# Cross-block prefetch of weights and embedding tiles in the recommender MLP kernel, with an earlier gram, fewer relocation DMAs and a peeled last block

A Trainium2 kernel in raw Bass, reviewed for correctness before it was run.

## The reference

~~~python
import numpy as np
import jax
import jax.numpy as jnp
def _softmax(x, axis=-1):
    return jax.nn.softmax(x, axis=axis)
def _gelu(x):
    return jax.nn.gelu(x, approximate=True)
def _silu(x):
    return jax.nn.silu(x)
def _sigmoid(x):
    return jax.nn.sigmoid(x)
def _layernorm(x, axis=-1, eps=1e-05):
    m = jnp.mean(x, axis=axis, keepdims=True)
    v = jnp.var(x, axis=axis, keepdims=True)
    return (x - m) / jnp.sqrt(v + eps)
def _scatter_add(tgt, idx, src, axis=0):
    return tgt.at[idx].add(src)
def _segment_sum(src, seg, n):
    return jax.ops.segment_sum(src, seg, n)
kernel_name = 'mk_rec_standalone_d1_rec_r8_79e6eb'
def setup_inputs(seed: int=0):
    np.random.seed(seed)
    _w = jnp.asarray
    def _rec_inputs():
        import jax
        import jax.numpy as jnp
        _rk = jax.random.key(seed)
        r_x = jax.random.randint(jax.random.fold_in(_rk, 1), (1024, 32), 0, 1000, jnp.int32)
        return r_x
    r_x = _rec_inputs()
    def _L0_rec_setup():
        import jax, jax.numpy as jnp
        import numpy as np
        F = 32
        V = 1000
        D = 64
        B = 1024
        P = F * (F - 1) // 2
        IN = F * D + P
        H1, H2, OUT = (1024, 512, 1000)
        key = jax.random.key(seed)
        ks = jax.random.split(key, 8)
        x = jax.random.randint(ks[0], (B, F), 0, V)
        emb_tables = jax.random.normal(ks[1], (F, V, D), dtype=jnp.float32) * 0.05
        W1 = jax.random.normal(ks[2], (IN, H1), dtype=jnp.float32) * (1.0 / np.sqrt(IN))
        b1 = jnp.zeros((H1,), dtype=jnp.float32)
        W2 = jax.random.normal(ks[3], (H1, H2), dtype=jnp.float32) * (1.0 / np.sqrt(H1))
        b2 = jnp.zeros((H2,), dtype=jnp.float32)
        W3 = jax.random.normal(ks[4], (H2, OUT), dtype=jnp.float32) * (1.0 / np.sqrt(H2))
        b3 = jnp.zeros((OUT,), dtype=jnp.float32)
        return {'x': x, 'emb_tables': emb_tables, 'W1': W1, 'b1': b1, 'W2': W2, 'b2': b2, 'W3': W3, 'b3': b3}
    _L0_rec_all = _L0_rec_setup()
    _L0_rec_in = {k: v for k, v in _L0_rec_all.items() if k in ('emb_tables', 'W1', 'b1', 'W2', 'b2', 'W3', 'b3')}
    del _L0_rec_all
    return {'r_x': r_x, 'L0_rec_emb_tables': _L0_rec_in['emb_tables'], 'L0_rec_W1': _L0_rec_in['W1'], 'L0_rec_b1': _L0_rec_in['b1'], 'L0_rec_W2': _L0_rec_in['W2'], 'L0_rec_b2': _L0_rec_in['b2'], 'L0_rec_W3': _L0_rec_in['W3'], 'L0_rec_b3': _L0_rec_in['b3']}
def reference(r_x, L0_rec_emb_tables, L0_rec_W1, L0_rec_b1, L0_rec_W2, L0_rec_b2, L0_rec_W3, L0_rec_b3):
    import jax
    import jax.numpy as jnp
    def _L0_rec_ref(x, emb_tables, W1, b1, W2, b2, W3, b3):
        import jax, jax.numpy as jnp
        import numpy as np
        F = 32
        V = 1000
        D = 64
        B = 1024
        P = F * (F - 1) // 2
        IN = F * D + P
        H1, H2, OUT = (1024, 512, 1000)
        e = emb_tables[jnp.arange(F)[None, :], x]
        gram = jnp.einsum('bid,bjd->bij', e, e)
        iu, ju = jnp.triu_indices(F, k=1)
        cross = gram[:, iu, ju]
        h = jnp.concatenate([e.reshape(B, F * D), cross], axis=1)
        h = jax.nn.relu(h @ W1 + b1)
        h = jax.nn.relu(h @ W2 + b2)
        logits = h @ W3 + b3
        return jax.nn.sigmoid(logits)
    y = _L0_rec_ref(r_x, L0_rec_emb_tables, L0_rec_W1, L0_rec_b1, L0_rec_W2, L0_rec_b2, L0_rec_W3, L0_rec_b3)
    return y
_drawn_inputs = setup_inputs
def setup_inputs(seed=0):
    import zlib
    import numpy as np
    out = dict(_drawn_inputs(seed))
    spreads = {'L0_rec_b1': (0.0, 0.384), 'L0_rec_b2': (0.0, 0.312), 'L0_rec_b3': (0.0, 0.1)}
    factors = {'L0_rec_emb_tables': 5.513, 'L0_rec_W1': 5.502}
    for name, (base, spread) in spreads.items():
        noise = np.random.default_rng([zlib.crc32(name.encode()), seed]).standard_normal(out[name].shape)
        drawn = base * np.exp(spread * noise) if base else spread * noise
        out[name] = jnp.asarray(drawn.astype(out[name].dtype))
    for name, factor in factors.items():
        out[name] = (out[name] * factor).astype(out[name].dtype)
    return out
~~~

## The kernel before

This version passed the check below.

~~~python
import concourse.bass as bass
from concourse import mybir
from contextlib import ExitStack
P = 128
B, F, V, D = 1024, 32, 1000, 64
H1, H2, OUT = 1024, 512, 1000
NB = 256
BLOCKS = B // NB
BT = NB // P
KT = F * D // P
QB = NB // 4
GJ = QB // 4
CROSS = 4
GROW = F + F // 2
OT = 125
RESIDENT = 12
RAWS = 4
RING = 4
def recsys_kernel(nc, x, tables, w1, b1, w2, b2, w3, b3, ident_in, out):
    fp32, fp32r, i32 = mybir.dt.float32, mybir.dt.float32r, mybir.dt.int32
    ALU = mybir.AluOpType
    ACT = mybir.ActivationFunctionType
    EMB = [("emb", k) for k in range(KT)]
    L2 = [("l2", k) for k in range(4)]
    PAIR = [("pair", k) for k in range(CROSS)]
    L3 = [("l3", k) for k in range(4)]
    FIRST, BODY, LAST = EMB + PAIR, EMB + L2 + PAIR + L3, L2 + L3
    GRAM_AFTER = KT - 2
    def first_seq(n):
        return len(BODY) * n + (len(FIRST) - len(BODY))
    def streamed(steps):
        return [s for s in steps if not (s[0] == "emb" and s[1] < RESIDENT)]
    assert len(FIRST) % RING == 0 and len(BODY) % RING == 0
    assert len(streamed(FIRST)) % RAWS == 0 and len(streamed(BODY)) % RAWS == 0
    def is_start(base):
        return isinstance(base, int) and base == 0
    def raw_uses(n):
        per_body, per_first = (len(streamed(x)) // RAWS for x in (BODY, FIRST))
        return per_body * n + (per_first - per_body)
    gd = nc.dram_tensor("gram_scratch", [F, GROW, NB], fp32, kind="Internal").ap()
    ctx = ExitStack()
    with ctx:
        def sb(name, shape, dt):
            return ctx.enter_context(nc.sbuf_tensor(name, shape, dt))
        def pb(name, shape, dt):
            return ctx.enter_context(nc.psum_tensor(name, shape, dt))
        def sem(name):
            return ctx.enter_context(nc.semaphore(name))
        xi = sb("xi", [P, BLOCKS, BT, F], i32)
        offs = sb("offs", [P, BT, F], i32)
        idx = sb("idx", [P, BT, F], i32)
        ident = sb("ident", [P, P], fp32)
        b1s = sb("b1s", [P, H1 // P], fp32)
        b2s = sb("b2s", [P, H2 // P], fp32)
        b3s = sb("b3s", [OT, OUT // OT], fp32)
        emb = sb("emb", [P, KT, BT, 2 * D], fp32)
        xhi = sb("xhi", [P, RING, NB], fp32r)
        xlo = sb("xlo", [P, RING, NB], fp32r)
        z = sb("z", [P, QB, 4, F], fp32)
        dg = sb("dg", [P, F, QB], fp32)
        gc = sb("gc", [P, CROSS, NB], fp32)
        gchi = sb("gchi", [P, CROSS, NB], fp32r)
        gclo = sb("gclo", [P, CROSS, NB], fp32r)
        h1hi = sb("h1hi", [P, H1 // P, NB], fp32r)
        h1lo = sb("h1lo", [P, H1 // P, NB], fp32r)
        h2hi = sb("h2hi", [P, H2 // P, NB], fp32r)
        h2lo = sb("h2lo", [P, H2 // P, NB], fp32r)
        res = sb("res", [OT, 2, 2 * NB], fp32)
        wres = sb("wres", [P, RESIDENT, H1], fp32)
        wraw = sb("wraw", [P, RAWS, H1], fp32)
        whi = sb("whi", [P, RING, H1], fp32r)
        wlo = sb("wlo", [P, RING, H1], fp32r)
        h1p = pb("h1p", [P, 4, 512], fp32)
        tgp = pb("tgp", [P, 2, 512], fp32)
        l2p = pb("l2p", [P, 2, 512], fp32)
        s_const = sem("s_const")
        s_x = sem("s_x")
        s_offs = sem("s_offs")
        s_idx = sem("s_idx")
        s_slot = sem("s_slot")
        s_emb = [sem(f"s_emb{k}") for k in range(KT)]
        s_res = [sem(f"s_res{k}") for k in range(RESIDENT)]
        s_raw = [sem(f"s_raw{k}") for k in range(RAWS)]
        s_whi = sem("s_whi")
        s_wlo = sem("s_wlo")
        s_used = sem("s_used")
        s_t = sem("s_t")
        s_xhi = sem("s_xhi")
        s_xlo = sem("s_xlo")
        s_gram = sem("s_gram")
        s_dga = sem("s_dga")
        s_dgv = sem("s_dgv")
        s_gdw = sem("s_gdw")
        s_gc = sem("s_gc")
        s_gchi = sem("s_gchi")
        s_gclo = sem("s_gclo")
        s_h1r = sem("s_h1r")
        s_h1hi = sem("s_h1hi")
        s_h1lo = sem("s_h1lo")
        s_h2r = sem("s_h2r")
        s_h2hi = sem("s_h2hi")
        s_h2lo = sem("s_h2lo")
        s_sig = sem("s_sig")
        s_out = [sem(f"s_out{k}") for k in range(2)]
        s_resfree = sem("s_resfree")
        block = ctx.enter_context(nc.Block())
        def raw_chunk(kind, k, r):
            if kind == "emb" and k < RESIDENT:
                return wres[:, k, :]
            return wraw[:, r % RAWS, 0:OUT if kind == "l3" else H1]
        def chunk_in_dram(kind, k):
            if kind == "emb":
                return w1[k]
            if kind == "pair":
                return w1[KT + k]
            return w2[k] if kind == "l2" else w3[k]
        @block.sync
        def _(sp):
            sp.dma_start(xi[:], x.rearrange("(n t s) f -> s n t f", t=BT, s=P)).then_inc(s_x, 16)
            sp.dma_start(ident[:], ident_in).then_inc(s_const, 16)
            sp.dma_start(b1s[:], b1).then_inc(s_const, 16)
            sp.dma_start(b2s[:], b2).then_inc(s_const, 16)
            sp.dma_start(b3s[:], b3).then_inc(s_const, 16)
            for k in range(RESIDENT):
                sp.dma_start(wres[:, k, :], w1[k]).then_inc(s_res[k], 16)
            def stream(steps, which, base):
                at = [u for u, step in enumerate(steps) if step in streamed(steps)]
                for r in which:
                    kind, k = steps[at[r]]
                    if r >= RAWS:
                        sp.wait_ge(s_wlo, base + at[r - RAWS] + 1)
                    elif not is_start(base):
                        sp.wait_ge(s_wlo, base - RAWS + r + 1)
                    sp.dma_start(wraw[:, r % RAWS, 0:OUT if kind == "l3" else H1],
                                 chunk_in_dram(kind, k)).then_inc(s_raw[r % RAWS], 16)
            def relocate(n):
                sp.wait_ge(s_dga, GJ // 2 * n + GJ // 2)
                sp.wait_ge(s_dgv, GJ // 2 * n + GJ // 2)
                for c in range(4):
                    sp.dma_start(gd[:, 0:F, QB * c:QB * (c + 1)],
                                 dg[F * c:F * (c + 1), :, :]).then_inc(s_gdw, 16)
                    sp.dma_start(gd[F // 2:F, F:GROW, QB * c:QB * (c + 1)],
                                 dg[F * c + F // 2:F * (c + 1), 0:F // 2, :]).then_inc(s_gdw, 16)
                sp.wait_ge(s_gdw, 128 * n + 128)
                for shift in range(1, F // 2 + 1):
                    t, kk = divmod(shift - 1, 4)
                    src = bass.AP(tensor=gd.tensor, offset=shift * NB,
                                  ap=[[(GROW + 1) * NB, F], [1, NB]])
                    sp.dma_start(gc[F * kk:F * (kk + 1), t, :], src).then_inc(s_gc, 16)
            sp.sem_inc(s_resfree, 1)
            stream(FIRST, range(len(streamed(FIRST))), 0)
            relocate(0)
            with sp.Fori(1, BLOCKS) as n:
                stream(BODY, range(2 * RAWS + 1), first_seq(n))
                sp.wait_ge(s_gclo, n)
                relocate(n)
                stream(BODY, range(2 * RAWS + 1, len(streamed(BODY))), first_seq(n))
                for j in range(2):
                    sp.wait_ge(s_out[j], 32 * n)
                sp.sem_inc(s_resfree, 1)
            stream(LAST, range(len(LAST)), first_seq(BLOCKS))
        @block.gpsimd
        def _(pool):
            nc.gpsimd.iota(offs[:], [[0, BT], [V, F]], base=0, channel_multiplier=0).then_inc(s_offs, 1)
            pool.wait_ge(s_x, 16)
            pool.wait_ge(s_offs, 1)
            def gather(n, later):
                for k in range(KT):
                    if later:
                        pool.wait_ge(s_t, KT * (n - 1) + k + 1)
                        pool.sem_inc(s_slot, 1)
                    for t in range(BT):
                        for f in range(2):
                            nc.gpsimd.indirect_dma_start(
                                emb[:, k, t, f * D:(f + 1) * D], None, tables,
                                bass.IndirectOffsetOnAxis(ap=idx[:, t, 2 * k + f:2 * k + f + 1], axis=0),
                            ).then_inc(s_emb[k], 16)
            nc.gpsimd.tensor_tensor(idx[:], xi[:, 0], offs[:], ALU.add).then_inc(s_idx, 1)
            pool.wait_ge(s_idx, 1)
            gather(0, False)
            with pool.Fori(1, BLOCKS) as n:
                for k in range(KT):
                    pool.wait_ge(s_emb[k], 32 * BT * n)
                nc.gpsimd.tensor_tensor(idx[:], xi[:, bass.ds(n, 1)].rearrange("p n t f -> p (n t) f"),
                                        offs[:], ALU.add).then_inc(s_idx, 1)
                pool.wait_ge(s_idx, n + 1)
                pool.sem_inc(s_slot, 1)
                gather(n, True)
        @block.scalar
        def _(act):
            act.wait_ge(s_const, 64)
            def weight_hi(steps, u, base, used):
                if u >= len(steps):
                    return
                kind, k = steps[u]
                r = sum(s in streamed(steps) for s in steps[:u])
                if kind == "emb" and k < RESIDENT:
                    act.wait_ge(s_res[k], 16)
                else:
                    act.wait_ge(s_raw[r % RAWS], 16 * (used + r // RAWS + 1))
                if u >= RING or not is_start(base):
                    act.wait_ge(s_used, base + u - RING + 1)
                src = raw_chunk(kind, k, r)
                nc.scalar.copy(whi[:, u % RING, 0:src.shape[1]], src).then_inc(s_whi, 1)
            def embedding_hi(n, k):
                if k >= KT:
                    return
                act.wait_ge(s_t, KT * n + k + 1)
                nc.scalar.copy(xhi[:, k % RING, :], tgp[:, k % 2, 0:NB])
                nc.scalar.copy(z[0:D, :, :, 2 * k].rearrange("d q c -> d c q"),
                               tgp[0:D, k % 2, 0:NB].rearrange("d (c q) -> d c q", c=4)).then_inc(s_xhi, 1)
            def gram_copies(n, later):
                if later:
                    act.wait_ge(s_gdw, 128 * n)
                for g in range(0, GJ, 2):
                    act.wait_ge(s_gram, GJ * n + g + 1)
                    for c in range(4):
                        last = nc.scalar.copy(
                            dg[F * c:F * (c + 1), :, 4 * g:4 * g + 4].rearrange("p j q -> p q j"),
                            tgp[F * c:F * (c + 1), g % 2, :].rearrange(
                                "p (q j) -> p q j", q=4)[:, :, F * c:F * (c + 1)])
                    last.then_inc(s_dga, 1)
            def pairs_hi(n):
                act.wait_ge(s_gc, 256 * n + 256)
                nc.scalar.copy(gchi[:], gc[:]).then_inc(s_gchi, 1)
            def layer(n, banks, src, dst, bias, done, relued, written, per_block):
                act.wait_ge(s_used, done)
                for j in banks:
                    for i in range(2):
                        last = nc.scalar.activation(src[:, j, NB * i:NB * (i + 1)],
                                                    src[:, j, NB * i:NB * (i + 1)], ACT.Relu,
                                                    bias=bias[:, 2 * j + i:2 * j + i + 1])
                    last.then_inc(relued, 1)
                for j in banks:
                    act.wait_ge(relued, per_block * n + j + 1)
                    nc.scalar.copy(dst[:, 2 * j:2 * j + 2, :],
                                   src[:, j, :].rearrange("p (i b) -> p i b", i=2)).then_inc(written, 1)
            def outputs(m, j, done):
                act.wait_ge(s_used, done)
                if j >= 2:
                    act.wait_ge(s_out[j % 2], 32 * m + 16)
                elif j == 0:
                    act.wait_ge(s_resfree, m + 1)
                for i in range(2):
                    last = nc.scalar.activation(res[:, j % 2, NB * i:NB * (i + 1)],
                                                l2p[0:OT, j % 2, NB * i:NB * (i + 1)], ACT.Sigmoid,
                                                bias=b3s[:, 2 * j + i:2 * j + i + 1])
                last.then_inc(s_sig, 1)
                act.wait_ge(s_sig, 4 * m + j + 1)
                act.dma_start(out.rearrange("(t p) b -> p t b", p=OT)[:, 2 * j:2 * j + 2, bass.ds(m * NB, NB)],
                              res[:, j % 2, :].rearrange("p (i b) -> p i b", i=2)).then_inc(s_out[j % 2], 16)
            def run(steps, n, m, base, used):
                for u in range(3):
                    weight_hi(steps, u, base, used)
                    if steps[u][0] == "emb" and u < 2:
                        embedding_hi(n, u)
                for u, (kind, k) in enumerate(steps):
                    if kind == "emb":
                        embedding_hi(n, k + 2)
                    weight_hi(steps, u + 3, base, used)
                    if kind == "emb" and k == GRAM_AFTER - 1:
                        gram_copies(n, not is_start(base))
                    if kind == "l2" and k == 1:
                        layer(m, [0], l2p, h2hi, b2s, base + u + 1, s_h2r, s_h2hi, 2)
                    if kind == "l2" and k == 3:
                        layer(m, [1], l2p, h2hi, b2s, base + u + 1, s_h2r, s_h2hi, 2)
                    if (kind, k) in (("l2", 2), ("emb", KT - 1)) and n is not None and (
                            kind == "l2" or len(steps) == len(FIRST)):
                        pairs_hi(n)
                    if kind == "pair" and k == CROSS - 1:
                        layer(n, range(4), h1p, h1hi, b1s, base + u + 1, s_h1r, s_h1hi, 4)
                    if kind == "l3":
                        outputs(m, k, base + u + 1)
            run(FIRST, 0, None, 0, 0)
            with act.Fori(1, BLOCKS) as n:
                run(BODY, n, n - 1, first_seq(n), raw_uses(n))
            run(LAST, None, BLOCKS - 1, first_seq(BLOCKS), raw_uses(BLOCKS))
            for j in range(2):
                act.wait_ge(s_out[j], 32 * BLOCKS)
        @block.vector
        def _(dve):
            nc.vector.memset(z[D:P], 0.0)
            def weight_lo(steps, u, base):
                if u >= len(steps):
                    return
                r = sum(s in streamed(steps) for s in steps[:u])
                src = raw_chunk(*steps[u], r)
                w = src.shape[1]
                dve.wait_ge(s_whi, base + u + 1)
                nc.vector.tensor_tensor(wlo[:, u % RING, 0:w], src, whi[:, u % RING, 0:w].bitcast(fp32),
                                        ALU.subtract).then_inc(s_wlo, 1)
            def embedding_lo(n, k):
                if k >= KT:
                    return
                dve.wait_ge(s_xhi, KT * n + k + 1)
                nc.vector.tensor_tensor(xlo[:, k % RING, :], tgp[:, k % 2, 0:NB],
                                        xhi[:, k % RING, :].bitcast(fp32), ALU.subtract)
                nc.vector.tensor_copy(z[0:D, :, :, 2 * k + 1].rearrange("d q c -> d c q"),
                                      tgp[D:P, k % 2, 0:NB].rearrange("d (c q) -> d c q", c=4)).then_inc(s_xlo, 1)
            def gram_copies(n, later):
                if later:
                    dve.wait_ge(s_gdw, 128 * n)
                for g in range(1, GJ, 2):
                    dve.wait_ge(s_gram, GJ * n + g + 1)
                    for c in range(4):
                        last = nc.vector.tensor_copy(
                            dg[F * c:F * (c + 1), :, 4 * g:4 * g + 4].rearrange("p j q -> p q j"),
                            tgp[F * c:F * (c + 1), g % 2, :].rearrange(
                                "p (q j) -> p q j", q=4)[:, :, F * c:F * (c + 1)])
                    last.then_inc(s_dgv, 1)
            def pairs_lo(n):
                dve.wait_ge(s_gchi, n + 1)
                nc.vector.tensor_tensor(gclo[:], gc[:], gchi[:].bitcast(fp32), ALU.subtract).then_inc(s_gclo, 1)
            def layer_lo(n, banks, src, hi, lo, hi_written, lo_written, per_block):
                for j in banks:
                    dve.wait_ge(hi_written, per_block * n + j + 1)
                    nc.vector.tensor_tensor(lo[:, 2 * j:2 * j + 2, :],
                                            src[:, j, :].rearrange("p (i b) -> p i b", i=2),
                                            hi[:, 2 * j:2 * j + 2, :].bitcast(fp32),
                                            ALU.subtract).then_inc(lo_written, 1)
            def run(steps, n, m, base):
                for u in range(3):
                    weight_lo(steps, u, base)
                    if steps[u][0] == "emb" and u < 2:
                        embedding_lo(n, u)
                for u, (kind, k) in enumerate(steps):
                    if kind == "emb":
                        embedding_lo(n, k + 2)
                    weight_lo(steps, u + 3, base)
                    if kind == "emb" and k == GRAM_AFTER - 1:
                        gram_copies(n, not is_start(base))
                    if kind == "l2" and k == 1:
                        layer_lo(m, [0], l2p, h2hi, h2lo, s_h2hi, s_h2lo, 2)
                    if kind == "l2" and k == 3:
                        layer_lo(m, [1], l2p, h2hi, h2lo, s_h2hi, s_h2lo, 2)
                    if (kind, k) in (("l2", 2), ("emb", KT - 1)) and n is not None and (
                            kind == "l2" or len(steps) == len(FIRST)):
                        pairs_lo(n)
                    if kind == "pair" and k == CROSS - 1:
                        layer_lo(n, range(4), h1p, h1hi, h1lo, s_h1hi, s_h1lo, 4)
            run(FIRST, 0, None, 0)
            with dve.Fori(1, BLOCKS) as n:
                run(BODY, n, n - 1, first_seq(n))
            run(LAST, None, BLOCKS - 1, first_seq(BLOCKS))
        @block.tensor
        def _(pe):
            pe.wait_ge(s_const, 64)
            def three(dst, slot, cols, hi, lo, start, stop):
                nc.tensor.matmul(dst, whi[:, slot, cols], hi, start=start, stop=False, skip_group_check=True)
                nc.tensor.matmul(dst, whi[:, slot, cols], lo, start=False, stop=False, skip_group_check=True)
                return nc.tensor.matmul(dst, wlo[:, slot, cols], hi, start=False, stop=stop,
                                        skip_group_check=True)
            def transposes(n, k, later):
                if k >= KT:
                    return
                pe.wait_ge(s_emb[k], 32 * BT * (n + 1))
                if k >= 2:
                    pe.wait_ge(s_xlo, KT * n + k - 1)
                elif later:
                    pe.wait_ge(s_dga, GJ // 2 * n)
                    pe.wait_ge(s_dgv, GJ // 2 * n)
                for t in range(BT):
                    last = nc.tensor.transpose(tgp[:, k % 2, P * t:P * (t + 1)], emb[:, k, t, :], ident[:])
                last.then_inc(s_t, 1)
            def gram(n):
                pe.wait_ge(s_xhi, KT * n + KT)
                pe.wait_ge(s_xlo, KT * n + KT)
                for g in range(GJ):
                    if g >= 2:
                        pe.wait_ge(s_dgv if g % 2 else s_dga, GJ // 2 * n + g // 2)
                    for i in range(4):
                        zq = z[:, 4 * g + i, :, :].rearrange("d c f -> d (c f)")
                        last = nc.tensor.matmul(tgp[:, g % 2, P * i:P * (i + 1)], zq, zq, start=True, stop=True)
                    last.then_inc(s_gram, 1)
            def run(steps, n, m, base):
                if steps[0][0] == "emb":
                    transposes(n, 0, not is_start(base))
                    transposes(n, 1, not is_start(base))
                for u, (kind, k) in enumerate(steps):
                    if kind == "emb":
                        if k == GRAM_AFTER:
                            gram(n)
                        transposes(n, k + 2, not is_start(base))
                    pe.wait_ge(s_wlo, base + u + 1)
                    {"emb": layer1, "pair": layer1, "l2": layer2, "l3": layer3}[kind](
                        kind, k, u % RING, m if kind in ("l2", "l3") else n, base).then_inc(s_used, 1)
            def layer1(kind, k, slot, n, base):
                if kind == "emb":
                    pe.wait_ge(s_xlo, KT * n + k + 1)
                    hi, lo = xhi[:, k % RING, :], xlo[:, k % RING, :]
                else:
                    if k == 0:
                        pe.wait_ge(s_gclo, n + 1)
                    hi, lo = gchi[:, k, :], gclo[:, k, :]
                first, final = (kind, k) == EMB[0], (kind, k) == PAIR[-1]
                for j in range(H1 // P):
                    if first and not is_start(base) and j % 2 == 0:
                        pe.wait_ge(s_h1lo, 4 * (n - 1) + j // 2 + 1)
                    last = three(h1p[:, j // 2, NB * (j % 2):NB * (j % 2 + 1)], slot,
                                 slice(P * j, P * (j + 1)), hi, lo, first and j % 2 == 0, final)
                return last
            def layer2(kind, k, slot, m, base):
                bank, half = k // 2, k % 2
                if k == 0:
                    pe.wait_ge(s_h1lo, 4 * m + 4)
                for c in range(4):
                    for i in range(2):
                        last = three(l2p[:, bank, NB * i:NB * (i + 1)], slot,
                                     slice(2 * P * c + P * i, 2 * P * c + P * (i + 1)),
                                     h1hi[:, 4 * half + c, :], h1lo[:, 4 * half + c, :],
                                     (half, c, i) == (0, 0, 0), (half, c) == (1, 3))
                return last
            def layer3(kind, k, slot, m, base):
                if k == 0:
                    pe.wait_ge(s_h2lo, 2 * m + 2)
                if k >= 2:
                    pe.wait_ge(s_sig, 4 * m + k - 1)
                for c in range(H2 // P):
                    for i in range(2):
                        last = three(l2p[0:OT, k % 2, NB * i:NB * (i + 1)], slot,
                                     slice(2 * OT * c + OT * i, 2 * OT * c + OT * (i + 1)),
                                     h2hi[:, c, :], h2lo[:, c, :], (c, i) == (0, 0), c == 3)
                return last
            run(FIRST, 0, None, 0)
            with pe.Fori(1, BLOCKS) as n:
                run(BODY, n, n - 1, first_seq(n))
            run(LAST, None, BLOCKS - 1, first_seq(BLOCKS))
def pair_rows():
    import numpy as np
    rows = np.full((CROSS, P), -1)
    for t in range(CROSS):
        for kk in range(4):
            shift = 4 * t + kk + 1
            for i in range(F if shift < F // 2 else F // 2):
                a, b = sorted((i, (i + shift) % F))
                rows[t, F * kk + i] = F * D + a * F - a * (a + 1) // 2 + b - a - 1
    return rows
def kernel(r_x, L0_rec_emb_tables, L0_rec_W1, L0_rec_b1, L0_rec_W2, L0_rec_b2, L0_rec_W3, L0_rec_b3):
    import numpy as np
    import concourse.bacc as bacc
    from concourse import mybir as mb
    from concourse.bass_utils import run_bass_kernel_spmd
    w1_in = np.asarray(L0_rec_W1)
    rows = pair_rows()
    w_pair = np.zeros((CROSS * P, H1), w1_in.dtype)
    w_pair[rows.ravel() >= 0] = w1_in[rows[rows >= 0]]
    w1 = np.concatenate([w1_in[:F * D], w_pair]).reshape(KT + CROSS, P, H1)
    w2 = np.asarray(L0_rec_W2).reshape(2, 4, P, 2, 2 * P).transpose(3, 0, 2, 1, 4).reshape(4, P, 8 * P)
    w3 = np.asarray(L0_rec_W3).reshape(4, P, 4, 2 * OT).transpose(2, 1, 0, 3).reshape(4, P, 8 * OT)
    arrays = {
        "x": np.asarray(r_x),
        "tables": np.asarray(L0_rec_emb_tables).reshape(F * V, D),
        "w1": w1,
        "b1": np.asarray(L0_rec_b1).reshape(H1 // P, P).T,
        "w2": w2,
        "b2": np.asarray(L0_rec_b2).reshape(H2 // P, P).T,
        "w3": w3,
        "b3": np.asarray(L0_rec_b3).reshape(OUT // OT, OT).T,
        "ident": np.eye(P, dtype=np.float32),
    }
    nc = bacc.Bacc("TRN2", target_bir_lowering=False, num_devices=1)
    args = [nc.dram_tensor(k + "_dram", v.shape, mb.dt.from_np(v.dtype), kind="ExternalInput").ap()
            for k, v in arrays.items()]
    out = nc.dram_tensor("out_dram", (OUT, B), mb.dt.float32, kind="ExternalOutput").ap()
    recsys_kernel(nc, *args, out)
    r = run_bass_kernel_spmd(nc, [{k + "_dram": np.ascontiguousarray(v) for k, v in arrays.items()}], core_ids=[0])
    return np.ascontiguousarray(np.asarray(r.results[0]["out_dram"]).T)
~~~

## The change

The change keeps the tensor engine fed across block boundaries. The last steps of one block now prepare the next block's first three weight chunks and first two embedding tiles, and the last looped block is peeled so that it can prefetch for the closing layer-2/layer-3 pass. The embedding ring grows to eight slots so that all tiles are transposed early and the gram starts at step 11, paid for by fewer resident weights. Pair relocation becomes four wide DMAs per block with a matching row order, the `z` clear is split up, startup loads are paced behind the gathers, and `s_resfree` gives way to a primed `s_out`.

~~~diff
--- before.py
+++ after.py
@@ -12,11 +12,12 @@
 GJ = QB // 4
 CROSS = 4
 GROW = F + F // 2
 OT = 125
-RESIDENT = 12
+RESIDENT = 8
 RAWS = 4
 RING = 4
+XRING = 8
 def recsys_kernel(nc, x, tables, w1, b1, w2, b2, w3, b3, ident_in, out):
     fp32, fp32r, i32 = mybir.dt.float32, mybir.dt.float32r, mybir.dt.int32
     ALU = mybir.AluOpType
     ACT = mybir.ActivationFunctionType
@@ -24,9 +25,14 @@
     L2 = [("l2", k) for k in range(4)]
     PAIR = [("pair", k) for k in range(CROSS)]
     L3 = [("l3", k) for k in range(4)]
     FIRST, BODY, LAST = EMB + PAIR, EMB + L2 + PAIR + L3, L2 + L3
-    GRAM_AFTER = KT - 2
+    GRAM_AFTER = KT - 5
+    AHEAD = {k: [k + 2] for k in range(6)} | {6: [8, 9], 7: [10, 11], 8: [12, 13], 9: [14], 10: [15]}
+    def tiles_ahead(steps, after, u):
+        kind, k = steps[u]
+        own = [(0, j) for j in AHEAD.get(k, [])] if kind == "emb" else []
+        return own + [(1, u + 2 - len(steps))] * (u + 2 >= len(steps) and after[:1] == EMB[:1])
     def first_seq(n):
         return len(BODY) * n + (len(FIRST) - len(BODY))
     def streamed(steps):
         return [s for s in steps if not (s[0] == "emb" and s[1] < RESIDENT)]
@@ -53,10 +59,10 @@
         b1s = sb("b1s", [P, H1 // P], fp32)
         b2s = sb("b2s", [P, H2 // P], fp32)
         b3s = sb("b3s", [OT, OUT // OT], fp32)
         emb = sb("emb", [P, KT, BT, 2 * D], fp32)
-        xhi = sb("xhi", [P, RING, NB], fp32r)
-        xlo = sb("xlo", [P, RING, NB], fp32r)
+        xhi = sb("xhi", [P, XRING, NB], fp32r)
+        xlo = sb("xlo", [P, XRING, NB], fp32r)
         z = sb("z", [P, QB, 4, F], fp32)
         dg = sb("dg", [P, F, QB], fp32)
         gc = sb("gc", [P, CROSS, NB], fp32)
         gchi = sb("gchi", [P, CROSS, NB], fp32r)
@@ -101,9 +107,8 @@
         s_h2hi = sem("s_h2hi")
         s_h2lo = sem("s_h2lo")
         s_sig = sem("s_sig")
         s_out = [sem(f"s_out{k}") for k in range(2)]
-        s_resfree = sem("s_resfree")
         block = ctx.enter_context(nc.Block())
         def raw_chunk(kind, k, r):
             if kind == "emb" and k < RESIDENT:
                 return wres[:, k, :]
@@ -121,8 +126,10 @@
             sp.dma_start(b1s[:], b1).then_inc(s_const, 16)
             sp.dma_start(b2s[:], b2).then_inc(s_const, 16)
             sp.dma_start(b3s[:], b3).then_inc(s_const, 16)
             for k in range(RESIDENT):
+                if k >= 3:
+                    sp.wait_ge(s_emb[k - 3], 32 * BT)
                 sp.dma_start(wres[:, k, :], w1[k]).then_inc(s_res[k], 16)
             def stream(steps, which, base):
                 at = [u for u, step in enumerate(steps) if step in streamed(steps)]
                 for r in which:
@@ -130,8 +137,10 @@
                     if r >= RAWS:
                         sp.wait_ge(s_wlo, base + at[r - RAWS] + 1)
                     elif not is_start(base):
                         sp.wait_ge(s_wlo, base - RAWS + r + 1)
+                    else:
+                        sp.wait_ge(s_emb[k - 3], 32 * BT)
                     sp.dma_start(wraw[:, r % RAWS, 0:OUT if kind == "l3" else H1],
                                  chunk_in_dram(kind, k)).then_inc(s_raw[r % RAWS], 16)
             def relocate(n):
                 sp.wait_ge(s_dga, GJ // 2 * n + GJ // 2)
@@ -141,24 +150,26 @@
                                  dg[F * c:F * (c + 1), :, :]).then_inc(s_gdw, 16)
                     sp.dma_start(gd[F // 2:F, F:GROW, QB * c:QB * (c + 1)],
                                  dg[F * c + F // 2:F * (c + 1), 0:F // 2, :]).then_inc(s_gdw, 16)
                 sp.wait_ge(s_gdw, 128 * n + 128)
-                for shift in range(1, F // 2 + 1):
-                    t, kk = divmod(shift - 1, 4)
-                    src = bass.AP(tensor=gd.tensor, offset=shift * NB,
-                                  ap=[[(GROW + 1) * NB, F], [1, NB]])
-                    sp.dma_start(gc[F * kk:F * (kk + 1), t, :], src).then_inc(s_gc, 16)
-            sp.sem_inc(s_resfree, 1)
-            stream(FIRST, range(len(streamed(FIRST))), 0)
-            relocate(0)
-            with sp.Fori(1, BLOCKS) as n:
-                stream(BODY, range(2 * RAWS + 1), first_seq(n))
-                sp.wait_ge(s_gclo, n)
+                for kk in range(4):
+                    src = bass.AP(tensor=gd.tensor, offset=(CROSS * kk + 1) * NB,
+                                  ap=[[(GROW + 1) * NB, F], [1, CROSS * NB]])
+                    sp.dma_start(gc[F * kk:F * (kk + 1), :, :].rearrange("i t b -> i (t b)"),
+                                 src).then_inc(s_gc, 16)
+            def loads(steps, n):
+                base = 0 if isinstance(n, int) and n == 0 else first_seq(n)
+                at = [u for u, step in enumerate(steps) if step in streamed(steps)]
+                early = sum(r < RAWS or at[r - RAWS] <= GRAM_AFTER + 2 for r in range(len(at)))
+                stream(steps, range(early), base)
+                if not is_start(base):
+                    sp.wait_ge(s_gclo, n)
                 relocate(n)
-                stream(BODY, range(2 * RAWS + 1, len(streamed(BODY))), first_seq(n))
-                for j in range(2):
-                    sp.wait_ge(s_out[j], 32 * n)
-                sp.sem_inc(s_resfree, 1)
+                stream(steps, range(early, len(at)), base)
+            loads(FIRST, 0)
+            with sp.Fori(1, BLOCKS - 1) as n:
+                loads(BODY, n)
+            loads(BODY, BLOCKS - 1)
             stream(LAST, range(len(LAST)), first_seq(BLOCKS))
         @block.gpsimd
         def _(pool):
             nc.gpsimd.iota(offs[:], [[0, BT], [V, F]], base=0, channel_multiplier=0).then_inc(s_offs, 1)
@@ -188,13 +199,15 @@
                 gather(n, True)
         @block.scalar
         def _(act):
             act.wait_ge(s_const, 64)
+            for j in range(2):
+                act.sem_inc(s_out[j], 16)
             def weight_hi(steps, u, base, used):
                 if u >= len(steps):
                     return
                 kind, k = steps[u]
-                r = sum(s in streamed(steps) for s in steps[:u])
+                r = sum(step in streamed(steps) for step in steps[:u])
                 if kind == "emb" and k < RESIDENT:
                     act.wait_ge(s_res[k], 16)
                 else:
                     act.wait_ge(s_raw[r % RAWS], 16 * (used + r // RAWS + 1))
@@ -202,12 +215,10 @@
                     act.wait_ge(s_used, base + u - RING + 1)
                 src = raw_chunk(kind, k, r)
                 nc.scalar.copy(whi[:, u % RING, 0:src.shape[1]], src).then_inc(s_whi, 1)
             def embedding_hi(n, k):
-                if k >= KT:
-                    return
                 act.wait_ge(s_t, KT * n + k + 1)
-                nc.scalar.copy(xhi[:, k % RING, :], tgp[:, k % 2, 0:NB])
+                nc.scalar.copy(xhi[:, k % XRING, :], tgp[:, k % 2, 0:NB])
                 nc.scalar.copy(z[0:D, :, :, 2 * k].rearrange("d q c -> d c q"),
                                tgp[0:D, k % 2, 0:NB].rearrange("d (c q) -> d c q", c=4)).then_inc(s_xhi, 1)
             def gram_copies(n, later):
                 if later:
@@ -220,9 +231,9 @@
                             tgp[F * c:F * (c + 1), g % 2, :].rearrange(
                                 "p (q j) -> p q j", q=4)[:, :, F * c:F * (c + 1)])
                     last.then_inc(s_dga, 1)
             def pairs_hi(n):
-                act.wait_ge(s_gc, 256 * n + 256)
+                act.wait_ge(s_gc, 64 * n + 64)
                 nc.scalar.copy(gchi[:], gc[:]).then_inc(s_gchi, 1)
             def layer(n, banks, src, dst, bias, done, relued, written, per_block):
                 act.wait_ge(s_used, done)
                 for j in banks:
@@ -236,29 +247,27 @@
                     nc.scalar.copy(dst[:, 2 * j:2 * j + 2, :],
                                    src[:, j, :].rearrange("p (i b) -> p i b", i=2)).then_inc(written, 1)
             def outputs(m, j, done):
                 act.wait_ge(s_used, done)
-                if j >= 2:
-                    act.wait_ge(s_out[j % 2], 32 * m + 16)
-                elif j == 0:
-                    act.wait_ge(s_resfree, m + 1)
+                act.wait_ge(s_out[j % 2], 32 * m + 16 * (j // 2 + 1))
                 for i in range(2):
                     last = nc.scalar.activation(res[:, j % 2, NB * i:NB * (i + 1)],
                                                 l2p[0:OT, j % 2, NB * i:NB * (i + 1)], ACT.Sigmoid,
                                                 bias=b3s[:, 2 * j + i:2 * j + i + 1])
                 last.then_inc(s_sig, 1)
                 act.wait_ge(s_sig, 4 * m + j + 1)
                 act.dma_start(out.rearrange("(t p) b -> p t b", p=OT)[:, 2 * j:2 * j + 2, bass.ds(m * NB, NB)],
                               res[:, j % 2, :].rearrange("p (i b) -> p i b", i=2)).then_inc(s_out[j % 2], 16)
-            def run(steps, n, m, base, used):
-                for u in range(3):
-                    weight_hi(steps, u, base, used)
-                    if steps[u][0] == "emb" and u < 2:
-                        embedding_hi(n, u)
+            def run(steps, after, n, m, base, used):
+                if is_start(base):
+                    for u in range(3):
+                        weight_hi(steps, u, base, used)
+                        if u < 2:
+                            embedding_hi(n, u)
                 for u, (kind, k) in enumerate(steps):
-                    if kind == "emb":
-                        embedding_hi(n, k + 2)
-                    weight_hi(steps, u + 3, base, used)
+                    for i, j in tiles_ahead(steps, after, u):
+                        embedding_hi(n + i, j)
+                    weight_hi(steps + after, u + 3, base, used)
                     if kind == "emb" and k == GRAM_AFTER - 1:
                         gram_copies(n, not is_start(base))
                     if kind == "l2" and k == 1:
                         layer(m, [0], l2p, h2hi, b2s, base + u + 1, s_h2r, s_h2hi, 2)
@@ -270,32 +279,35 @@
                     if kind == "pair" and k == CROSS - 1:
                         layer(n, range(4), h1p, h1hi, b1s, base + u + 1, s_h1r, s_h1hi, 4)
                     if kind == "l3":
                         outputs(m, k, base + u + 1)
-            run(FIRST, 0, None, 0, 0)
-            with act.Fori(1, BLOCKS) as n:
-                run(BODY, n, n - 1, first_seq(n), raw_uses(n))
-            run(LAST, None, BLOCKS - 1, first_seq(BLOCKS), raw_uses(BLOCKS))
+            run(FIRST, BODY, 0, None, 0, 0)
+            with act.Fori(1, BLOCKS - 1) as n:
+                run(BODY, BODY, n, n - 1, first_seq(n), raw_uses(n))
+            n = BLOCKS - 1
+            run(BODY, LAST, n, n - 1, first_seq(n), raw_uses(n))
+            run(LAST, [], None, n, first_seq(BLOCKS), raw_uses(BLOCKS))
             for j in range(2):
-                act.wait_ge(s_out[j], 32 * BLOCKS)
+                act.wait_ge(s_out[j], 32 * BLOCKS + 16)
         @block.vector
         def _(dve):
-            nc.vector.memset(z[D:P], 0.0)
+            def clear(part):
+                nc.vector.memset(z[D:P, QB // 8 * part:QB // 8 * (part + 1)], 0.0)
+            for part in range(4):
+                clear(part)
             def weight_lo(steps, u, base):
                 if u >= len(steps):
                     return
-                r = sum(s in streamed(steps) for s in steps[:u])
+                r = sum(step in streamed(steps) for step in steps[:u])
                 src = raw_chunk(*steps[u], r)
                 w = src.shape[1]
                 dve.wait_ge(s_whi, base + u + 1)
                 nc.vector.tensor_tensor(wlo[:, u % RING, 0:w], src, whi[:, u % RING, 0:w].bitcast(fp32),
                                         ALU.subtract).then_inc(s_wlo, 1)
             def embedding_lo(n, k):
-                if k >= KT:
-                    return
                 dve.wait_ge(s_xhi, KT * n + k + 1)
-                nc.vector.tensor_tensor(xlo[:, k % RING, :], tgp[:, k % 2, 0:NB],
-                                        xhi[:, k % RING, :].bitcast(fp32), ALU.subtract)
+                nc.vector.tensor_tensor(xlo[:, k % XRING, :], tgp[:, k % 2, 0:NB],
+                                        xhi[:, k % XRING, :].bitcast(fp32), ALU.subtract)
                 nc.vector.tensor_copy(z[0:D, :, :, 2 * k + 1].rearrange("d q c -> d c q"),
                                       tgp[D:P, k % 2, 0:NB].rearrange("d (c q) -> d c q", c=4)).then_inc(s_xlo, 1)
             def gram_copies(n, later):
                 if later:
@@ -317,17 +329,20 @@
                     nc.vector.tensor_tensor(lo[:, 2 * j:2 * j + 2, :],
                                             src[:, j, :].rearrange("p (i b) -> p i b", i=2),
                                             hi[:, 2 * j:2 * j + 2, :].bitcast(fp32),
                                             ALU.subtract).then_inc(lo_written, 1)
-            def run(steps, n, m, base):
-                for u in range(3):
-                    weight_lo(steps, u, base)
-                    if steps[u][0] == "emb" and u < 2:
-                        embedding_lo(n, u)
+            def run(steps, after, n, m, base):
+                if is_start(base):
+                    for u in range(3):
+                        weight_lo(steps, u, base)
+                        if u < 2:
+                            embedding_lo(n, u)
                 for u, (kind, k) in enumerate(steps):
-                    if kind == "emb":
-                        embedding_lo(n, k + 2)
-                    weight_lo(steps, u + 3, base)
+                    for i, j in tiles_ahead(steps, after, u):
+                        embedding_lo(n + i, j)
+                    weight_lo(steps + after, u + 3, base)
+                    if is_start(base) and u < 4:
+                        clear(4 + u)
                     if kind == "emb" and k == GRAM_AFTER - 1:
                         gram_copies(n, not is_start(base))
                     if kind == "l2" and k == 1:
                         layer_lo(m, [0], l2p, h2hi, h2lo, s_h2hi, s_h2lo, 2)
@@ -337,27 +352,27 @@
                             kind == "l2" or len(steps) == len(FIRST)):
                         pairs_lo(n)
                     if kind == "pair" and k == CROSS - 1:
                         layer_lo(n, range(4), h1p, h1hi, h1lo, s_h1hi, s_h1lo, 4)
-            run(FIRST, 0, None, 0)
-            with dve.Fori(1, BLOCKS) as n:
-                run(BODY, n, n - 1, first_seq(n))
-            run(LAST, None, BLOCKS - 1, first_seq(BLOCKS))
+            run(FIRST, BODY, 0, None, 0)
+            with dve.Fori(1, BLOCKS - 1) as n:
+                run(BODY, BODY, n, n - 1, first_seq(n))
+            n = BLOCKS - 1
+            run(BODY, LAST, n, n - 1, first_seq(n))
+            run(LAST, [], None, n, first_seq(BLOCKS))
         @block.tensor
         def _(pe):
             pe.wait_ge(s_const, 64)
             def three(dst, slot, cols, hi, lo, start, stop):
                 nc.tensor.matmul(dst, whi[:, slot, cols], hi, start=start, stop=False, skip_group_check=True)
                 nc.tensor.matmul(dst, whi[:, slot, cols], lo, start=False, stop=False, skip_group_check=True)
                 return nc.tensor.matmul(dst, wlo[:, slot, cols], hi, start=False, stop=stop,
                                         skip_group_check=True)
-            def transposes(n, k, later):
-                if k >= KT:
-                    return
+            def transposes(n, k):
                 pe.wait_ge(s_emb[k], 32 * BT * (n + 1))
                 if k >= 2:
                     pe.wait_ge(s_xlo, KT * n + k - 1)
-                elif later:
+                elif not (isinstance(n, int) and n == 0):
                     pe.wait_ge(s_dga, GJ // 2 * n)
                     pe.wait_ge(s_dgv, GJ // 2 * n)
                 for t in range(BT):
                     last = nc.tensor.transpose(tgp[:, k % 2, P * t:P * (t + 1)], emb[:, k, t, :], ident[:])
@@ -371,24 +386,24 @@
                     for i in range(4):
                         zq = z[:, 4 * g + i, :, :].rearrange("d c f -> d (c f)")
                         last = nc.tensor.matmul(tgp[:, g % 2, P * i:P * (i + 1)], zq, zq, start=True, stop=True)
                     last.then_inc(s_gram, 1)
-            def run(steps, n, m, base):
-                if steps[0][0] == "emb":
-                    transposes(n, 0, not is_start(base))
-                    transposes(n, 1, not is_start(base))
+            def run(steps, after, n, m, base):
+                if is_start(base):
+                    transposes(n, 0)
+                    transposes(n, 1)
                 for u, (kind, k) in enumerate(steps):
-                    if kind == "emb":
-                        if k == GRAM_AFTER:
-                            gram(n)
-                        transposes(n, k + 2, not is_start(base))
+                    if (kind, k) == ("emb", GRAM_AFTER):
+                        gram(n)
+                    for i, j in tiles_ahead(steps, after, u):
+                        transposes(n + i, j)
                     pe.wait_ge(s_wlo, base + u + 1)
                     {"emb": layer1, "pair": layer1, "l2": layer2, "l3": layer3}[kind](
                         kind, k, u % RING, m if kind in ("l2", "l3") else n, base).then_inc(s_used, 1)
             def layer1(kind, k, slot, n, base):
                 if kind == "emb":
                     pe.wait_ge(s_xlo, KT * n + k + 1)
-                    hi, lo = xhi[:, k % RING, :], xlo[:, k % RING, :]
+                    hi, lo = xhi[:, k % XRING, :], xlo[:, k % XRING, :]
                 else:
                     if k == 0:
                         pe.wait_ge(s_gclo, n + 1)
                     hi, lo = gchi[:, k, :], gclo[:, k, :]
@@ -420,18 +435,20 @@
                         last = three(l2p[0:OT, k % 2, NB * i:NB * (i + 1)], slot,
                                      slice(2 * OT * c + OT * i, 2 * OT * c + OT * (i + 1)),
                                      h2hi[:, c, :], h2lo[:, c, :], (c, i) == (0, 0), c == 3)
                 return last
-            run(FIRST, 0, None, 0)
-            with pe.Fori(1, BLOCKS) as n:
-                run(BODY, n, n - 1, first_seq(n))
-            run(LAST, None, BLOCKS - 1, first_seq(BLOCKS))
+            run(FIRST, BODY, 0, None, 0)
+            with pe.Fori(1, BLOCKS - 1) as n:
+                run(BODY, BODY, n, n - 1, first_seq(n))
+            n = BLOCKS - 1
+            run(BODY, LAST, n, n - 1, first_seq(n))
+            run(LAST, [], None, n, first_seq(BLOCKS))
 def pair_rows():
     import numpy as np
     rows = np.full((CROSS, P), -1)
     for t in range(CROSS):
         for kk in range(4):
-            shift = 4 * t + kk + 1
+            shift = CROSS * kk + t + 1
             for i in range(F if shift < F // 2 else F // 2):
                 a, b = sorted((i, (i + shift) % F))
                 rows[t, F * kk + i] = F * D + a * F - a * (a + 1) // 2 + b - a - 1
     return rows
~~~

## The check

The check is the build for the chip, then a run in the instruction-level simulator with its race detector on. The run must end, and the outputs must be finite and agree with the reference within bounds. The ways it can end:

A. it passes
B. a data race: two accesses to the same memory (SBUF, PSUM or DRAM) that nothing orders, a PSUM bank conflict among them
C. a semaphore race: a wait that different increments can meet, or an increment or clear that is not ordered with a wait and can change what the wait sees
D. deadlock or hang: instructions wait on each other for ever, whether the build finds the cycle, the simulator stops, or the run times out
E. NaN or inf turns up in an output or on the way
F. wrong values: finite, but they differ from the reference by more than the check allows
G. a read of memory that was never written or still holds another tile's data, or an access out of bounds
H. the build refuses the kernel: no space, an operand or instruction that the hardware rules do not allow, or a check of the builder such as low-precision accumulation
I. the chip stops the program with an error

## The review, before the run

**Embedding ring (safe).** `AHEAD` issues tiles 8 and 9 at step 6, 10 and 11 at 7, 12 and 13 at 8, 14 at 9, and 15 at 10. With `k % XRING`, tile k reuses the slot of tile k-8. That tile was consumed at step k-8, before PE issues `transposes(n, k)`, and ACT waits on `s_t`. The next block's tiles 0 and 1 reuse slots last read at steps 8 and 9.

**`tgp` and `z` (safe).** Tile k waits for `s_xlo` of tile k-2. Tiles 0 and 1 of block n+1 wait for `s_dga` and `s_dgv` at 8(n+1). `z` is rewritten only after a transpose that follows `gram(n)` on PE. `clear(4..7)` runs in DVE steps 0–3, before the last `s_xlo` increments that `gram` awaits.

**Weight rings (safe).**
- 20 and 28 steps, and 12 and 20 streamed chunks, are all multiples of 4.
- `raw_uses` gives 3, 8, 13, 18.
- The prefetch of LAST's first chunk has r=20 and used=13, so it waits for 16·19. That is the 19th load of slot 0.

**SP order (safe).** `early` is 10. Load r=9 needs `s_wlo` for step 13, which DVE produces before its gram copies, so there is no cycle. The startup waits on `s_emb[k - 3]` depend only on the first gather, which waits for nothing downstream.

**Relocation (safe).** `gc[32kk+i, t]` receives `gd[i, i+4kk+t+1]`, matching `shift = CROSS * kk + t + 1`. The last element read is 393215 of 393216, and every row read was written. Four DMAs give 64 per block, as `pairs_hi` expects.

**`s_out`.** Priming by 16 gives waits of 16, 32, 48 and so on, ending at 144 = 16 + 8·16. Each DMA is issued after the previous wait, so no other increment can meet a wait. Mixing an engine increment into a DMA semaphore is unusual but ordered.

**SBUF (safe).** Residents free 16 KiB and the larger rings take 8 KiB.

**`l2p` between the peeled BODY (n=3) and LAST (least trusted).** `layer2` with k=0 starts overwriting `l2p` bank 0. Its own wait is only `s_h1lo >= 4 * m + 4`, plus `pe.wait_ge(s_wlo, base + u + 1)`. Nothing in it waits for the previous sigmoids.

In the old code, LAST's first three `weight_hi` calls came after all of BODY's `outputs` in ACT order. `s_wlo` therefore ordered PE behind those reads.

Now `weight_hi(steps + after, u + 3, ...)` runs ahead:
- Base for n=3 is 76, so LAST starts at sequence 104.
- LAST 0 is split at ACT step 25, before `outputs(2, 1)`.
- LAST 1 is split at step 26, before `outputs(2, 2)`.
- LAST 2 is split at step 27, before `outputs(2, 3)`.

`outputs(2, 2)` reads `l2p[0:OT, 0]` with the Sigmoid. PE's last `s_sig` wait is in layer3 k=3: `4 * m + k - 1` = 10, which covers only j=0 and j=1. `s_wlo` at 105 and `s_h1lo` at 16 are both reachable without that read, whose increment takes `s_sig` to 11. So LAST's first matmul, with `start=True`, writes bank 0 with no order against the sigmoid read.

Bank 1 has the same hole. LAST step 2 (`bank = k // 2` = 1) waits for `s_wlo` 107, which is available before `outputs(2, 3)` has read bank 1.

Looped blocks are safe: layer 2 comes at step 16, whose weight split follows the previous block's outputs on ACT. Only the peeled tail puts layer 2 straight after layer 3.

Timing probably hides it in values, since layer3 k=3 runs 24 matmuls on bank 1 first. A detector that follows semaphore order should still report the write against the read. The Trainium skill's "PSUM — Partial Sum Buffer" page also says TensorE writes and ScalarE reads of one bank and quadrant must be semaphore-guarded. A wait on `s_sig` at 4m in layer2 k=0 would close it.

**Numerics.** The high/low splitting is unchanged.

Chances: A 17%, B 68%, C 5%, D 2%, E 1%, F 2%, G 1%, H 3%, I 1%.

Forecast: B.

## The result

The version failed with a data race.

~~~text
PsumBankConflict: PSUM bank conflict (core 0): PE WRITE(l2p) and the earlier Activation READ(l2p) both use PSUM bank 6, partitions 0-31, and nothing orders them: the earlier instruction is Activation instruction #464 and engine PE is only synchronized with Activation instructions through #460. Two engines may not access one 2048-byte PSUM bank within the same 32-partition quadrant at the same time, reads included and whether or not their bytes overlap (here partitions 0-124 on Activation and 0-127 on PE): the bank is one single-ported RAM per partition and the hardware does not arbitrate. On trn2 the NEFF runs to completion and NRT reports TRAINIUM_NC_ERROR_TYPE_PSUM_COLLISION (NRT_EXEC_COMPLETED_WITH_ERR, code 1004), a colliding read can return corrupted data and a colliding Activation or DVE write is mostly dropped; measured for every pairing of a PE write, an Activation read or write and a DVE read or write in one block, clean across quadrants and across banks. Order the two with a semaphore wait, or put them on different banks. (neuron-cc's scheduler fences such pairs, in a pass concourse does not run; Tile serializes the accesses to each PSUM bank.)
Prior Instruction I-1585 : ACT Activation out=[dt.float32@res_set+256:[[1024, 125], [1, 256]]] in=[dt.float32@l2p_set+256:[[1024, 125], [1, 256]], dt.float32@b3s_set+5:[[8, 125], [1, 1]], 1, 0] func=ActivationFunctionType.Sigmoid  update:S[s_sig]++1
Current Instruction I-4802 :  PE Matmult wait:S[s_h1lo]>=16 out=[dt.float32@l2p_set:[[1024, 128], [1, 256]]] in=[dt.float32r@h1hi_set:[[2048, 128], [1, 256]], dt.float32r@whi_set:[[4096, 128], [1, 128]]] start_tensor_calc=True stop_tensor_calc=False tile_size=(128, 128) tile_position=(0, 0) 
~~~

## The repair

A later version passed the same check. Against the failing version:

~~~diff
--- before.py
+++ after.py
@@ -417,6 +417,8 @@
             def layer2(kind, k, slot, m, base):
                 bank, half = k // 2, k % 2
                 if k == 0:
+                    if isinstance(m, int):
+                        pe.wait_ge(s_sig, 4 * m)
                     pe.wait_ge(s_h1lo, 4 * m + 4)
                 for c in range(4):
                     for i in range(2):
~~~

## Why

**What collided.** The read is `outputs(2, 2)`, second half. Its bias is `b3s_set+5`, and `2 * j + i` = 5 gives j=2, i=1. The output at `res_set+256` and the input at `l2p_set+256` agree with that.

The write is a matmul into `l2p_set` that waits on `S[s_h1lo]>=16`. That is `pe.wait_ge(s_h1lo, 4 * m + 4)` with m=3, so it is the first matmul of `layer2`, k=0, in the LAST pass. `h1p` takes four banks and `tgp` two, so bank 6 is `l2p` bank 0, which layer 3's chunk 2 also uses (`k % 2`).

**What ordered them before.** No line ever stated this order. In the old `run(LAST, ...)`, the loop `for u in range(3)` called `weight_hi` after the whole BODY, so LAST's first weight copy followed every Sigmoid on ACT. PE's wait on `s_wlo` reached back through DVE and `s_whi` to that copy. Layer 2 was therefore behind the Sigmoids by accident of program order.

**What removed it.** The start-up loop now runs only under `if is_start(base)`. The peeled block calls `run(BODY, LAST, ...)`, where `weight_hi(steps + after, u + 3, base, used)` prepares LAST's chunks ahead.

With base 76, LAST begins at sequence 104. Its chunk 0 is split at BODY step 25, before `outputs(2, 1)`. On reaching LAST, PE has these links to ACT:
- `s_wlo` at 105 reaches the copy at step 25.
- `s_sig` at `4 * m + k - 1` = 10, from layer 3 k=3, reaches the end of `outputs(2, 1)`.
- `s_h1lo` at 16 reaches the layer-1 work at step 23.

All three lie before `outputs(2, 2)` at step 26. The tool says the same: PE is synchronised only through #460 and the read is #464. Which instruction #460 is cannot be counted out for certain from the page, though the end of `outputs(2, 1)` would fit.

By the same lines, the first half of `outputs(2, 2)` is unordered too. It reads the very columns that the matmul overwrites with `start=True`. Bank 1 is open as well: LAST step 2 needs only `s_wlo` at 107, whose copy precedes `outputs(2, 3)`. The tool printed only one pair.

**The repair.** The line `pe.wait_ge(s_sig, 4 * m)` waits for 12 when m=3. `s_sig` rises once per `outputs`, on its second activation, so 12 means all four outputs of block 2 have read `l2p`. PE runs in order, so this covers the write to bank 1 two steps later as well. It is a real cure, because it supplies the missing dependency.

It does not close a cycle. `outputs(2, 3)` needs PE's BODY step 27, which stands before the new wait in PE's code.

The guard `isinstance(m, int)` also admits the peeled BODY, with m=2 and a wait for 8. That wait is redundant there: step 16's weight is copied at step 13, after the previous block's outputs on ACT. The looped block is skipped and is ordered in the same way.

The larger embedding ring, the earlier gram, the four-DMA relocation, the primed `s_out` and the paced loads have no part in the fault. They are unchanged in the version that passed.

**Not settled.** The message does not show whether any value was wrong in the failing run. In that run the read came earlier than the write.

## On a chip

The hazard is there on a chip too. The tool message and the Trainium skill's page "PSUM — Partial Sum Buffer" both say that a TensorE write and a ScalarE read of one bank and quadrant at the same time raise a collision error (status 1004), and that the read can return wrong data. By the code, a matmul that ran early could also overwrite logits before the Sigmoid read them; whether the timing on a chip would bring the two together is not run.

## The review in hindsight

The review named the fault, the place and the letter. The deciding step was to ask what had ordered layer 2 behind the previous Sigmoids in the old code. It found only an indirect chain, in "`s_wlo` therefore ordered PE behind those reads", and then placed each of LAST's hoisted `weight_hi` calls against the `outputs` call that follows it on ACT.

It then checked the remaining PE waits on that path with numbers: `s_sig` 10, `s_wlo` 105 and `s_h1lo` 16. None reaches `outputs(2, 2)`, which is the read in the message. It also separated the looped blocks from the peeled tail correctly. The wait it proposed, on `s_sig` at 4m in `layer2` k=0, is the one the repair uses. The remark that timing probably hides the fault in values remains unshown.

## What to carry to other kernels

When work is hoisted across a loop or phase boundary, list the orderings that the old position supplied by program order alone, and find a wait that still states each one. Where two phases share a PSUM bank and quadrant, check that some wait, direct or through other engines, puts the next matmul that writes there behind every read still outstanding, even when the two use different columns. Check the peeled tail separately, because a different step can follow there than in the loop.
